# A change to a kernel

A Trainium2 kernel in raw Bass. Each change is traced through the code before it is run; then its result is given, and at the end why.

## The inputs

From the reference program:

~~~python
kernel_name = 'mk_flamingo_gated_d1_seqx_r8_c08aa6'
~~~

The reference program's inputs, by name, type and shape:

~~~text
x: float32 [128, 64, 128]
ctx_1024: float32 [128, 64, 128]
g_xattn: float32 [1]
g_ffn: float32 [1]
L0_ffn_router_w: float32 [8, 128]
L0_ffn_experts_bias: float32 [8]
L0_ffn_w1: float32 [8, 128, 256]
L0_ffn_w3: float32 [8, 128, 256]
L0_ffn_w2: float32 [8, 256, 128]
L0_ffn_sw1: float32 [1, 128, 256]
L0_ffn_sw3: float32 [1, 128, 256]
L0_ffn_sw2: float32 [1, 256, 128]
~~~

## The kernel

This version passes the check below. Parts that the changes do not touch are left out, as marked.

~~~python
import concourse.bass as bass
from concourse import mybir
from contextlib import ExitStack
def gated_attention_moe(nc, x, ctx_in, g_xattn, g_ffn, router_w, experts_bias, w1, w3, w2, sw1, sw3, sw2, out):
    fp32 = mybir.dt.float32
    bf16 = mybir.dt.bfloat16
    i32 = mybir.dt.int32
    ALU = mybir.AluOpType
    ACT = mybir.ActivationFunctionType
    X = mybir.AxisListType.X
    P = 128
    B, S, D = x.shape
    NH = 16
    HD = D // NH
    E, _, H = w1.shape
    HC = H // P
    K = 2
    T = 8
    CHUNK = T * P
    CHUNKS = B * S // CHUNK
    TOKEN_WORDS = CHUNK * D
    SCALE = float(HD) ** -0.5
    EPS = 1e-5
    NEG = -1e30
    ROUTED = K * T + E - 1
    HEAD = 3
    TAIL = ROUTED - HEAD
    BLOCKS = ROUTED + T
    FIRST = T + HEAD
    CAND = E * T
    SPARE = E - 1
    REGION = (CAND + SPARE) * P
    XR, YR = 6, 4
    XSLOTS = [len(range(j, ROUTED, XR)) for j in range(XR)]
    SLOTS = [len(range(j, ROUTED, YR)) for j in range(YR)]
    TURN, DOWN = 2, 3
    AHEAD = 2
    FETCH = 5
    LEAD = 12
    GATHERED = 7
    WIDTH = [(NH - g) * HD for g in range(NH)]
    START = [T * sum(WIDTH[:g]) for g in range(NH)]
    PAIRS = T * sum(WIDTH)
    POOL_DIAGS = [g for g in range(NH) if g in (1, 3, 5, 7, 9, 11, 13, 15)]
    DVE_DIAGS = [g for g in range(NH) if g not in POOL_DIAGS]
    PV_COST = 1.2
    QK_AFTER = 2
    def diagonal(g):
        return T * WIDTH[g] / 960 + .06
    FINISH = [("att", "dve", 1, 1.2), ("x1", "dve", 2, 1.3), ("ln2a", "dve", 3, 2.2), ("ln2b0", "act", 6, 0),
              ("ln2b1", "act", 7, 0), ("turn0", "pe", 7, .5), ("turned0", "act", 7, 0), ("turn1", "pe", 8, .5),
              ("turned1", "act", 8, 0), ("logit", "pe", 9, .3), ("top1", "dve", 10, 1.7), ("top2", "dve", 11, 1.7),
              ("rank", "pe", 12, .5), ("pos", "dve", 13, 1.9), ("seq", "pe", 14, .1), ("hit", "dve", 15, .5),
              ("table", "pe", 16, .1), ("tab", "dve", 17, .2)]
    ATTEND = [(("score", g), diagonal(g), 0) for g in DVE_DIAGS + POOL_DIAGS]
    ATTEND += [((name, half), 1.15, 0) for name in ("max", "sub") for half in range(2)]
    ATTEND += [("exp", 0, 0), ("ln1a", 2.2, 0), (("sum", 0), 1.4, 0), (("sum", 1), 1.4, 0)]
    for g in range(NH):
        ATTEND += [(("pv", g), diagonal(g), PV_COST * diagonal(g))]
        if QK_AFTER <= g < QK_AFTER + len(DVE_DIAGS):
            early = DVE_DIAGS[g - QK_AFTER]
            ATTEND += [(("qk", early), diagonal(early), 0)]
    NEXT = ["ln1a"] + [("qk", g) for g in DVE_DIAGS]
    FINISH_DVE = [name for name, engine, _, _ in FINISH if engine == "dve"] + ["share"]
    FINISH_PE = [name for name, engine, _, _ in FINISH if engine == "pe"]
    ATTEND_UNITS = [name for name, _, _ in ATTEND if name != "exp"]
    COMBINE = [(("comb", t), 1.1) for t in range(0, T, 2)]
    def places(blocks, lead, finishes, attends, nexts, combines):
        blocks = [("", 0, 0)] * lead + blocks
        steps = len(blocks) + DOWN if blocks else 1
        at = {}
        spare_dve = [.35 * (lead <= k < len(blocks)) + .27 * (0 <= k - DOWN < len(blocks) and blocks[k - DOWN][0] == "s")
                     for k in range(steps)]
        spare_pe = [.86 * (lead <= k < len(blocks)) + .22 * (lead <= k - TURN < len(blocks)) + .43 * (lead <= k - DOWN < len(blocks)) +
                    .11 * is_routed(blocks, k + AHEAD) for k in range(steps)]
        for name, engine, turn, cost in FINISH if finishes else []:
            turn = min(turn, steps - 1)
            at[name] = turn
            if engine == "dve":
                spare_dve[turn] += cost
            elif engine == "pe":
                spare_pe[turn] += cost
        for n, (name, cost) in enumerate(COMBINE if combines else []):
            at[name] = min(TAIL + GATHERED + 2 * n, steps - 1)
            spare_dve[at[name]] += cost
        if attends:
            for pace in range(100, 10000, 5):
                k, place, dve, pe = 0, {}, 0.0, 0.0
                units = [u for u in ATTEND if nexts or u[0] not in NEXT]
                for name, cd, cp in units:
                    first = place["ln1a"] + 4 if name[0] == "qk" else at["ln2b1"] if name == "ln1a" and finishes else 0
                    while k < min(first, steps - 1) or max(dve + spare_dve[k] + cd / 2, pe + spare_pe[k] + cp / 2) > pace / 100:
                        dve = max(dve + spare_dve[k] - pace / 100, 0.0)
                        pe = max(pe + spare_pe[k] - pace / 100, 0.0)
                        k += 1
                        if k >= steps:
                            break
                    if k >= steps:
                        break
                    place[name] = k
                    dve += cd
                    pe += cp
                if len(place) == len(units):
                    break
            at.update(place)
            if nexts:
                at["ln1b0"] = min(at["ln1a"] + 2, steps - 1)
                at["ln1b1"] = min(at["ln1a"] + 3, steps - 1)
        if finishes:
            at["dexp"] = max(at["exp"], at["top2"]) if attends else at["pos"]
            at["share"] = max(at["dexp"] + 1, at["pos"]) if steps > 1 else 0
        return at
    def blocks_of(m, full=True):
        tail = [("r", 2, r) for r in range(HEAD, ROUTED)] if full else []
        head = ROUTED if m == CHUNKS else HEAD
        return tail + [("s", 1, t) for t in range(T)] + [("r", 1, r) for r in range(head)]
    def is_routed(blocks, k):
        return 0 <= k < len(blocks) and blocks[k][0] == "r"
    def copies(blocks, k):
        return 0 <= k - TURN < len(blocks) or is_routed(blocks, k + AHEAD)
    def copies_of(blocks):
        return sum(copies(blocks, k) for k in range(-AHEAD, len(blocks) + TURN))
    class Step:
        def __init__(self, i, h):
            self.i, self.h = i, h
            self.m = 2 * i + h
            m = self.m
            self.fixed = isinstance(m, int)
            early = self.fixed and m < 2
            self.attends = not self.fixed or m < CHUNKS
            self.blocks = [] if self.fixed and m in (-1, 0, CHUNKS + 1) else blocks_of(m if self.fixed else 2, not early)
            self.steps = len(self.blocks) + DOWN if self.blocks else 1
            self.combines = not early
            self.finishes = not self.fixed or 1 <= m <= CHUNKS
            self.nexts = not self.fixed or m < CHUNKS - 1
            self.lead = LEAD if self.fixed and m == 1 else 0
            self.at = places(self.blocks, self.lead, self.finishes, self.attends, self.nexts,
                             self.combines and not (self.fixed and m > CHUNKS))
            self.norm1 = 0 if self.fixed and m < 0 else 2 * m + 1
            self.buf1 = 0 if self.fixed and m < 0 else 1
            self.norm2 = 2 * m if self.attends else 2 * m - 1
            self.buf2 = 0 if self.attends else 1
            self.n0 = 0 if early else FIRST + (m - 2) * BLOCKS
            self.r0 = 0 if early else HEAD + (m - 2) * ROUTED
            self.s0 = 0 if early else (m - 1) * T
            self.c0 = 0 if early else copies_of(blocks_of(1, False)) + (m - 2) * copies_of(blocks_of(2))
        def units(self, k, names):
            return [u for u in names if self.at.get(u) == k]
        def chunk(self, back):
            return self.m - back
        def parity(self, back):
            return (self.h - back) % 2
        def order(self, back):
            return self.i + (self.h - back - self.parity(back)) // 2
        def copies_through(self, k):
            return self.c0 + sum(copies(self.blocks, j) for j in range(-AHEAD, k + 1))
        def routed_before(self, k):
            return self.r0 + sum(b[0] == "r" for b in self.blocks[:k])
        def shared_before(self, k):
            return self.s0 + sum(b[0] == "s" for b in self.blocks[:k])
    def need(eng, sem, count):
        if not isinstance(count, int) or count > 0:
            eng.wait_ge(sem, count)
    x_f = x.rearrange("b s d -> (b s d)")
    c_f = ctx_in.rearrange("b s d -> (b s d)")
    o_f = out.rearrange("b s d -> (b s d)")
    rows_in = nc.dram_tensor("rows_in", [2 * REGION, D], fp32, kind="Internal").ap()
    rows_out = nc.dram_tensor("rows_out", [2 * REGION, D], fp32, kind="Internal").ap()
    def tokens(flat, at):
        return flat[bass.ds(at, TOKEN_WORDS)].rearrange("(p t d) -> p t d", p=P, t=T)
    stack = ExitStack()
    with stack:
        def sb(name, shape, dt=fp32):
            return stack.enter_context(nc.sbuf_tensor(name, shape, dt))
        def pb(name, shape):
            return stack.enter_context(nc.psum_tensor(name, shape, fp32))
        def sem(name):
            return stack.enter_context(nc.semaphore(name))
        w13 = sb("w13", [P, E + 1, 2 * H])
        w2s = sb("w2s", [P, E + 1, HC * D])
        rw = sb("rw", [E, D])
        rwT = sb("rwT", [P, E])
        bias = sb("bias", [P, E])
        rev = sb("rev", [P, E])
        region = sb("region", [P, 2, E])
        ident = sb("ident", [P, P])
        below = sb("below", [P, P], bf16)
        ones = sb("ones", [P, P], bf16)
        mhalf = sb("mhalf", [P, T])
        eps = sb("eps", [P, T])
        zero = sb("zero", [P, K * T])
        pause = sb("pause", [P, 1])
        pause2 = sb("pause2", [P, 1])
        pause3 = sb("pause3", [P, 1])
        hold = sb("hold", [P, 1])
        num = sb("num", [P, ROUTED])
        owner = sb("owner", [P, E])
        fills = sb("fills", [P, 1])
        cand = sb("cand", [P, 2], bf16)
        candf = sb("candf", [P, 2])
        empty = sb("empty", [P, D])
        gate = sb("gate", [P, 2])
        tg = sb("tg", [P, 2])
        xt = sb("xt", [P, 2, T, D])
        ct = sb("ct", [P, 2, T, D])
        stats = sb("stats", [P, T, 6])
        mv = sb("mv", [P, T, 2])
        ve = sb("ve", [P, T])
        nmean = sb("nmean", [P, T])
        rstd = sb("rstd", [P, 2, T])
        shift = sb("shift", [P, 2, T])
        minus = sb("minus", [P, T])
        xn1 = sb("xn1", [P, T, D])
        prod = sb("prod", [P, PAIRS])
        pv = sb("pv", [P, PAIRS])
        sc = sb("sc", [P, T, NH, NH])
        ex = sb("ex", [P, T, NH, NH])
        mx = sb("mx", [P, T, NH])
        sm = sb("sm", [P, T, NH])
        rs = sb("rs", [P, T, NH])
        att = sb("att", [P, T, D])
        x1 = sb("x1", [P, 2, T, D])
        xn2 = sb("xn2", [P, T, D])
        xnT = sb("xnT", [P, T, P])
        lg = sb("lg", [P, T, E])
        lg2 = sb("lg2", [P, T, E])
# ... lines 227 to 262 left out
        LOGIT = ps_l[:, 0:T * E].rearrange("p (t e) -> p t e", t=T)
        RANK = ps_l[:, T * E:2 * T * E].rearrange("p (t e) -> p t e", t=T)
        COUNT = ps_l[:, 2 * T * E:2 * T * E + E]
        SEQ = ps_l[:, 2 * T * E + E:2 * T * E + E + 1]
        TABLE = ps_l[0:1, 256:256 + 2 * ROUTED]
        names = ("small w cst ident0 ident gates tanh rwt rwtc fill in0 in1 stats mv ve rstd nm shift xn qkp qkd pause pause2 "
                 "score mx sub exp sum rs pv o att x1 xnt xntc logit route d dexp cw mask rank pos posi used "
                 "seqp hit tabp tab sc0 sc1 gu sil eo et y xt turned yev sh part comb out hold pause3").split()
        s = {n: sem("s_" + n) for n in names}
# ... lines 272 to 276 left out
        def diag(buf, g):
            return buf[:, START[g]:START[g] + T * WIDTH[g]]
        def tiled(ap, n):
            return ap.rearrange("p (t w) -> p t w", t=n)
        def paired(ap):
            return ap.rearrange("p (t q d) -> p t q d", t=T, d=HD)
        def by_head(ap):
            return ap.rearrange("p t (q d) -> p t q d", d=HD)
        block = stack.enter_context(nc.Block())
        @block.sync
        def _(sp):
            def load(at, h):
                sp.dma_start(xt[:, h], tokens(x_f, at)).then_inc(s_in[h], 16)
                sp.dma_start(ct[:, h], tokens(c_f, at)).then_inc(s_in[h], 16)
            load(0, 0)
            sp.dma_start(rw[:], router_w).then_inc(s["small"], 16)
# ... lines 293 to 309 left out
            def known(*counts):
                return [c if isinstance(c, int) else sp.to_reg(c) for c in counts]
            def step(st, more):
                blocks = st.blocks
                rows = {}
                def fetch(k):
# ... lines 316 to 319 left out
                    made, scattered, turned = known(chunk + 1 if st.fixed else 1, 16 * K * T * (st.order(back) + 1),
                                                    ROUTED * chunk + (r - XR + 1 if r >= XR else 0) + 1)
                    if r == 0 and st.fixed:
                        sp.wait_ge(s["tab"], made)
                    row = sp.value_load(table[0:1, par, r:r + 1], min_val=0, max_val=CAND + SPARE - 1)
# ... lines 325 to 328 left out
                def store(k):
# ... lines 330 to 336 left out
                    if r == 0:
                        need(sp, s["comb"], combined)
                    if r == ROUTED - 1 and not st.fixed:
                        sp.wait_ge(s["tab"], made_next)
                    sp.dma_start(rows_out[bass.ds(row, P), :], yr[:, j]).then_inc(s_ys[par][j], 16)
                for k in range(FETCH):
                    if k < len(blocks):
                        fetch(k)
                for k in range(st.steps):
                    if k == (0 if st.lead else 3) and more:
                        at = (st.m + 1) * TOKEN_WORDS
                        done, = known(st.m)
                        sp.wait_ge(s["x1"], done)
                        load(at, st.parity(1))
                    if k + FETCH < len(blocks):
                        fetch(k + FETCH)
                    if 0 <= k - DOWN < len(blocks):
                        store(k - DOWN)
            step(Step(0, 1), True)
# ... lines 356 to 362 left out
        def _(pool):
# ... lines 364 to 383 left out
            nc.gpsimd.affine_select(out=ident[:], in_=ident[:], compare_op=ALU.not_equal, fill=1.0, base=0,
                                    pattern=[[-1, P]], channel_multiplier=1).then_inc(s["ident"], 1)
            nc.gpsimd.affine_select(out=below[:], in_=below[:], compare_op=ALU.is_ge, fill=0.0, base=-1,
                                    pattern=[[1, P]], channel_multiplier=-1).then_inc(s["ident"], 1)
            nc.gpsimd.affine_select(out=owner[:], in_=owner[:], compare_op=ALU.is_ge, fill=0.0, base=0,
                                    pattern=[[-T, E]], channel_multiplier=1).then_inc(s["ident"], 1)
            pool.wait_ge(s["ident"], 3)
            nc.gpsimd.affine_select(out=owner[:], in_=owner[:], compare_op=ALU.is_ge, fill=0.0, base=T - 1,
                                    pattern=[[T, E]], channel_multiplier=-1).then_inc(s["ident"], 1)
            pool.wait_ge(s["cst"], 11)
            def inv_std(n, buf):
                pool.wait_ge(s["mv"], T * (n + 1))
                need(pool, s["shift"], n)
                need(pool, s["xn"], T * (n - 1))
                nc.gpsimd.tensor_tensor(ve[:], mv[:, :, 1], eps[:], ALU.add).then_inc(s["ve"], 1)
                nc.gpsimd.tensor_tensor(nmean[:], mv[:, :, 0], minus[:], ALU.mult).then_inc(s["nm"], 1)
                pool.wait_ge(s["ve"], n + 1)
                nc.gpsimd.tensor_tensor(rstd[:, buf], ve[:], mhalf[:], ALU.pow).then_inc(s["rstd"], 1)
                pool.wait_ge(s["nm"], n + 1)
                pool.wait_ge(s["rstd"], n + 1)
                nc.gpsimd.tensor_tensor(shift[:, buf], nmean[:], rstd[:, buf], ALU.mult).then_inc(s["shift"], 1)
            def products(st, diags):
                m = st.m
                if diags[0] == POOL_DIAGS[0]:
                    pool.wait_ge(s["xn"], T * (2 * m if not st.fixed or m > 0 else 1))
                    need(pool, s["score"], NH * m)
                for g in diags:
                    nc.gpsimd.tensor_tensor(tiled(diag(prod, g), T), xn1[:, :, g * HD:],
                                            ct[:, st.h, :, 0:WIDTH[g]], ALU.mult).then_inc(s["qkp"], 1)
            def scatter(st):
                par, c = st.parity(1), st.chunk(1)
                if st.fixed and c == 0:
                    pool.wait_ge(s["fill"], 32)
                pool.wait_ge(s["pos"], c + 1)
                pool.wait_ge(s["comb"], T * (c - 1) + 1) if not isinstance(c, int) or c > 0 else None
                pool.wait_ge(s["xt"], ROUTED * (c - 1) + 1) if not isinstance(c, int) or c > 0 else None
                nc.gpsimd.tensor_tensor(idx[:, par], pos[:], zeroi[:], ALU.add).then_inc(s["posi"], 1)
                pool.wait_ge(s["posi"], c + 1)
                nc.gpsimd.tensor_tensor(pause[:], zero[:, 0:1], zero[:, 1:2], ALU.add).then_inc(s["pause"], 1)
                for k in range(K):
                    for t in range(T):
                        pool.indirect_dma_start(
                            rows_in, bass.IndirectOffsetOnAxis(ap=idx[:, par, k * T + t:k * T + t + 1], axis=0),
                            xn2[:, t], None).then_inc(s_sc[par], 16)
            def gather(st):
                par, c = st.parity(2), st.chunk(2)
                pool.wait_ge(s["out"], 16 * (c + 1))
                for j in range(YR):
                    pool.wait_ge(s_ys[par][j], 16 * SLOTS[j] * (st.order(2) + 1))
                if st.fixed:
                    pool.wait_ge(s["pause2"], c)
                nc.gpsimd.tensor_tensor(pause2[:], zero[:, 0:1], zero[:, 1:2], ALU.add).then_inc(s["pause2"], 1)
                for t in range(T):
                    for k, dst in ((0, ya), (1, yb)):
                        pool.indirect_dma_start(
                            dst[:, t], None, rows_out,
                            bass.IndirectOffsetOnAxis(ap=idx[:, par, k * T + t:k * T + t + 1], axis=0))\
                            .then_inc(s_ga[t], 16)
            def step(st):
                if st.attends:
                    products(st, POOL_DIAGS[:2])
                if st.finishes:
                    inv_std(st.norm2, st.buf2)
                if st.attends:
                    products(st, POOL_DIAGS[2:])
                if st.nexts:
                    inv_std(st.norm1, st.buf1)
                if st.finishes:
                    scatter(st)
                if st.combines:
                    gather(st)
            inv_std(0, 0)
            step(Step(0, 0))
            step(Step(0, 1))
            with pool.Fori(1, CHUNKS // 2 - 1) as i:
                for h in range(2):
                    step(Step(i, h))
            step(Step(CHUNKS // 2 - 1, 0))
            step(Step(CHUNKS // 2 - 1, 1))
            step(Step(CHUNKS // 2, 0))
            step(Step(CHUNKS // 2, 1))
        @block.vector
        def _(dve):
            nc.vector.memset(sc[:], NEG).then_inc(s["route"], 1)
            nc.vector.memset(seq[:], 0.0).then_inc(s["comb"], 1)
            dve.wait_ge(s["cst"], 11)
            dve.wait_ge(s["ident"], 4)
            dve.wait_ge(s["comb"], 1)
            nc.vector.tensor_tensor(cnt[:], owner[:], rev[:], ALU.mult).then_inc(s["route"], 1)
            dve.wait_ge(s["route"], 2)
            nc.vector.reduce_sum(cnt1[:], cnt[:], X).then_inc(s["route"], 1)
            dve.wait_ge(s["route"], 3)
            nc.vector.tensor_scalar(candf[:, 1:2], cnt1[:], -1.0, float(E), ALU.mult, ALU.add).then_inc(s["route"], 1)
            dve.wait_ge(s["route"], 4)
            nc.vector.tensor_copy(cand[:], candf[:]).then_inc(s["route"], 1)
            nc.vector.tensor_scalar(usedf[:], candf[:, 1:2], float(-T * P), None, ALU.mult).then_inc(s["route"], 1)
            dve.wait_ge(s["route"], 6)
            nc.vector.scalar_tensor_tensor(fills[:], candf[:, 0:1], float(P), usedf[:], ALU.mult, ALU.add)\
                .then_inc(s["route"], 1)
            nc.vector.reduce_sum(cnt1[:], owner[:], X).then_inc(s["route"], 1)
            dve.wait_ge(s["route"], 8)
            nc.vector.scalar_tensor_tensor(usedf[:], fills[:], 1.0, cnt1[:], ALU.add, ALU.mult).then_inc(s["route"], 1)
            dve.wait_ge(s["route"], 9)
            nc.vector.tensor_scalar(fills[:], usedf[:], -1.0, None, ALU.add).then_inc(s["route"], 1)
            dve.wait_ge(s["route"], 10)
            R0 = 10
            dve.wait_ge(s["tanh"], 1)
            dve.wait_ge(s["small"], 32)
            def norm_stats(src, n):
                for t in range(T):
                    nc.vector.bn_stats(stats[:, t, :], src[:, t, :]).then_inc(s["stats"], 1)
                dve.wait_ge(s["stats"], T * (n + 1))
                need(dve, s["shift"], n)
                nc.vector.memset(hold[:], 0.0).then_inc(s["hold"], 1)
                for t in range(T):
                    nc.vector.bn_aggr(mv[:, t, :], stats[:, t, :]).then_inc(s["mv"], 1)
            def over_e(ap):
                return ap.unsqueeze(2).broadcast_to([P, T, E])
            LINKS = 20
            def attend(st, unit):
                m, h = st.m, st.h
                ch = ct[:, h]
                nh = st.parity(-1)
                name, g = unit if isinstance(unit, tuple) else (unit, None)
                part = slice(g * T // 2, (g + 1) * T // 2) if name in ("max", "sub", "sum") else None
                if name == "ln1a":
                    dve.wait_ge(s_in[nh], 32 * (st.order(-1) + 1))
                    norm_stats(xt[:, nh], st.norm1)
                elif name == "qk":
                    if g == DVE_DIAGS[0]:
                        dve.wait_ge(s["xn"], T * (st.norm1 + 1))
                    nc.vector.tensor_tensor(tiled(diag(prod, g), T), xn1[:, :, g * HD:], ct[:, nh, :, 0:WIDTH[g]],
                                            ALU.mult).then_inc(s["qkd"], 1)
                elif name == "score":
                    if g in DVE_DIAGS:
                        dve.wait_ge(s["qkd"], len(DVE_DIAGS) * m + DVE_DIAGS.index(g) + 1)
                    else:
                        dve.wait_ge(s["qkp"], len(POOL_DIAGS) * m + POOL_DIAGS.index(g) + 1)
                    nc.vector.tensor_reduce(sc[:, :, g:NH, g], paired(diag(prod, g)), X, ALU.add).then_inc(s["score"], 1)
                elif name == "max":
                    dve.wait_ge(s["score"], NH * (m + 1))
                    nc.vector.reduce_max(mx[:, part], sc[:, part], X).then_inc(s["mx"], 1)
                elif name == "sub":
                    dve.wait_ge(s["mx"], 2 * m + g + 1)
                    nc.vector.tensor_tensor(ex[:, part], sc[:, part], mx[:, part].unsqueeze(3).broadcast_to([P, T // 2, NH, NH]),
                                            ALU.subtract).then_inc(s["sub"], 1)
                elif name == "sum":
                    dve.wait_ge(s["exp"], 2 * m + g + 1)
                    nc.vector.reduce_sum(sm[:, part], ex[:, part], X).then_inc(s["sum"], 1)
                    dve.wait_ge(s["sum"], 2 * m + g + 1)
                    nc.vector.reciprocal(rs[:, part], sm[:, part]).then_inc(s["rs"], 1)
                elif name == "pv":
                    if g == 0:
                        need(dve, s["o"], m)
                        dve.wait_ge(s["exp"], 2 * m + 2)
                    nc.vector.tensor_tensor(paired(diag(pv, g)), by_head(ch)[:, :, 0:NH - g, :],
                                            ex[:, :, g:NH, g].unsqueeze(3).broadcast_to([P, T, NH - g, HD]),
                                            ALU.mult).then_inc(s["pv"], 1)
            def finish(st, unit):
                c, h = st.chunk(1), st.parity(1)
                base = R0 + LINKS * c
                def link(ins, n):
                    ins.then_inc(s["route"], 1)
                    dve.wait_ge(s["route"], base + n)
                def top(k, src):
                    link(nc.vector.reduce_max(m12[:, k], src[:], X), 2 + 6 * k)
                    link(nc.vector.tensor_tensor(eq[:], src[:], over_e(m12[:, k]), ALU.is_equal), 3 + 6 * k)
                    link(nc.vector.tensor_tensor(key[:], eq[:], rev[:].unsqueeze(1).broadcast_to([P, T, E]), ALU.mult), 4 + 6 * k)
                    link(nc.vector.reduce_max(kk[:, k], key[:], X), 5 + 6 * k)
                    link(nc.vector.tensor_tensor(oh[:, k], key[:], over_e(kk[:, k]), ALU.is_equal), 6 + 6 * k)
                if unit == "att":
                    dve.wait_ge(s["rs"], 2 * c + 2)
                    dve.wait_ge(s["o"], c + 1)
                    nc.vector.tensor_tensor(by_head(att[:]), by_head(ps_o[:]),
                                            rs[:].unsqueeze(3).broadcast_to([P, T, NH, HD]), ALU.mult).then_inc(s["att"], 1)
                elif unit == "x1":
                    dve.wait_ge(s["att"], c + 1)
                    nc.vector.scalar_tensor_tensor(x1[:, h], att[:], tg[:, 0:1], xt[:, h], ALU.mult, ALU.add)\
                        .then_inc(s["x1"], 1)
                elif unit == "ln2a":
                    dve.wait_ge(s["x1"], c + 1)
                    nc.vector.memset(hold[:], 0.0).then_inc(s["hold"], 1)
                    norm_stats(x1[:, h], st.norm2)
                elif unit == "top1":
                    dve.wait_ge(s["logit"], c + 1)
                    link(nc.vector.tensor_tensor(lg[:], LOGIT, bias[:].unsqueeze(1).broadcast_to([P, T, E]), ALU.add), 1)
                    top(0, lg)
                elif unit == "top2":
                    link(nc.vector.scalar_tensor_tensor(lg2[:], oh[:, 0], NEG, lg[:], ALU.mult, ALU.add), 7)
                    top(1, lg2)
                    nc.vector.tensor_tensor(mask[:], oh[:, 0], oh[:, 1], ALU.add).then_inc(s["mask"], 1)
                    nc.vector.tensor_tensor(dd[:, 0], m12[:, 1], m12[:, 0], ALU.subtract).then_inc(s["d"], 1)
                elif unit == "pos":
                    dve.wait_ge(s["rank"], c + 1)
                    link(nc.vector.tensor_tensor(posf[:], RANK, region[:, h].unsqueeze(1).broadcast_to([P, T, E]), ALU.add), 13)
                    link(nc.vector.tensor_tensor(posm[:, 0], posf[:], oh[:, 0], ALU.mult), 14)
                    link(nc.vector.tensor_tensor(posm[:, 1], posf[:], oh[:, 1], ALU.mult), 15)
                    need(dve, s["posi"], c)
                    link(nc.vector.reduce_sum(posr[:], posm[:].rearrange("p k t e -> p (k t) e"), X), 16)
                    nc.vector.tensor_copy(pos[:], posr[:]).then_inc(s["pos"], 1)
                    link(nc.vector.tensor_tensor(cnt[:], COUNT, owner[:], ALU.mult), 17)
                    link(nc.vector.reduce_sum(cnt1[:], cnt[:], X), 18)
                    link(nc.vector.tensor_tensor(usedf[:], cnt1[:], fills[:], ALU.is_gt), 19)
                    nc.vector.tensor_copy(used[:], usedf[:]).then_inc(s["used"], 1)
                elif unit == "hit":
                    dve.wait_ge(s["seqp"], c + 1)
                    link(nc.vector.tensor_copy(seq[:], SEQ), 20)
                    nc.vector.tensor_scalar(hit[:], num[:], seq[:], usedf[:], ALU.is_equal, ALU.mult).then_inc(s["hit"], 1)
                elif unit == "tab":
                    dve.wait_ge(s["tabp"], c + 1)
                    nc.vector.tensor_copy(table[0:1, h], TABLE).then_inc(s["tab"], 1)
                elif unit == "share":
                    dve.wait_ge(s["dexp"], c + 1)
                    nc.vector.tensor_scalar(dd[:, 2], dd[:, 1], 1.0, None, ALU.add).then_inc(s["cw"], 1)
                    dve.wait_ge(s["cw"], 4 * c + 1)
                    nc.vector.reciprocal(share[:, 0], dd[:, 2]).then_inc(s["cw"], 1)
                    dve.wait_ge(s["cw"], 4 * c + 2)
                    nc.vector.tensor_tensor(share[:, 1], share[:, 0], dd[:, 1], ALU.mult).then_inc(s["cw"], 1)
                    dve.wait_ge(s["cw"], 4 * c + 3)
                    nc.vector.tensor_scalar(cw[:, h], share[:], tg[:, 1:2], None, ALU.mult).then_inc(s["cw"], 1)
            def expert(st, k):
                blocks = st.blocks
                if 0 <= k < len(blocks):
                    n = st.n0 + k
                    dve.wait_ge(s["sil"], n + 1)
                    need(dve, s["et"], n - 2 if k >= 3 else st.n0)
                    nc.vector.tensor_tensor(eo[:, k % 3], sil[:, k % 2], ps_g[k % 2][:, H:], ALU.mult).then_inc(s["eo"], 1)
                j = k - DOWN
                if 0 <= j < len(blocks) and blocks[j][0] == "s":
                    t = blocks[j][2]
                    par = st.parity(1)
                    dve.wait_ge(s["y"], st.n0 + j + 1)
                    nc.vector.scalar_tensor_tensor(xo[:, par, t], ps_y[j % 2][:, 0:D], tg[:, 1:2], x1[:, par, t],
                                                   ALU.mult, ALU.add).then_inc(s["sh"], 1)
            def combine(st, t0):
                par, c = st.parity(2), st.chunk(2)
                dve.wait_ge(s["cw"], 4 * (c + 1))
                for t in (t0, t0 + 1):
                    dve.wait_ge(s_ga[t], 32 * (c + 1))
                    nc.vector.scalar_tensor_tensor(ya[:, t], ya[:, t], cw[:, par, 0, t:t + 1], xo[:, par, t],
                                                   ALU.mult, ALU.add).then_inc(s["part"], 1)
                for t in (t0, t0 + 1):
                    dve.wait_ge(s["part"], T * c + t + 1)
                    nc.vector.scalar_tensor_tensor(ya[:, t], yb[:, t], cw[:, par, 1, t:t + 1], ya[:, t],
                                                   ALU.mult, ALU.add).then_inc(s["comb"], 1)
            def step(st):
                for k in range(st.lead + st.steps):
                    expert(st, k - st.lead)
                    for unit in st.units(k, FINISH_DVE):
                        finish(st, unit)
                    for unit in st.units(k, ATTEND_UNITS):
                        attend(st, unit)
                    for unit, _ in COMBINE:
                        if st.at.get(unit) == k:
                            combine(st, unit[1])
                if st.combines and not st.attends and st.m == CHUNKS + 1:
                    for t in range(0, T, 2):
                        combine(st, t)
            for unit in NEXT:
                attend(Step(-1, 1), unit)
            step(Step(0, 0))
            step(Step(0, 1))
            with dve.Fori(1, CHUNKS // 2 - 1) as i:
                for h in range(2):
                    step(Step(i, h))
            step(Step(CHUNKS // 2 - 1, 0))
            step(Step(CHUNKS // 2 - 1, 1))
            step(Step(CHUNKS // 2, 0))
            step(Step(CHUNKS // 2, 1))
        @block.scalar
        def _(act):
# ... lines 655 to 661 left out
            def normalise(src, dst, n, buf, half):
                act.wait_ge(s["shift"], n + 1)
                for t in range(half * T // 2, (half + 1) * T // 2):
                    nc.scalar.activation(dst[:, t], src[:, t], ACT.Identity, bias=shift[:, buf, t:t + 1],
                                         scale=rstd[:, buf, t:t + 1]).then_inc(s["xn"], 1)
            def attend(st, unit):
                m = st.m
                if unit in ("ln1b0", "ln1b1"):
                    need(act, s["qkp"], len(POOL_DIAGS) * (m + 1))
                    need(act, s["qkd"], len(DVE_DIAGS) * (m + 1))
                    normalise(xt[:, st.parity(-1)], xn1, st.norm1, st.buf1, unit == "ln1b1")
                elif unit == "exp":
                    for half in range(2):
                        act.wait_ge(s["sub"], 2 * m + half + 1)
                        part = slice(half * T // 2, (half + 1) * T // 2)
                        nc.scalar.activation(ex[:, part], ex[:, part], ACT.Exp, scale=SCALE).then_inc(s["exp"], 1)
            def finish(st, unit):
                c, back = st.chunk(1), 1
                if unit in ("ln2b0", "ln2b1"):
                    if not st.fixed or c > 0:
                        act.wait_ge(s_sc[st.parity(back + 1)], 16 * K * T * (st.order(back + 1) + 1))
                        act.wait_ge(s["xnt"], T * c)
                    normalise(x1[:, st.parity(back)], xn2, st.norm2, st.buf2, unit == "ln2b1")
                elif unit in ("turned0", "turned1"):
                    half = int(unit == "turned1")
                    need(act, s["gu"], st.n0)
                    act.wait_ge(s["xnt"], T * c + T // 2 * (half + 1))
                    nc.scalar.copy(xnT[:, half * T // 2:(half + 1) * T // 2], ps_x[:]).then_inc(s["xntc"], 1)
                elif unit == "dexp":
                    act.wait_ge(s["d"], c + 1)
                    nc.scalar.activation(dd[:, 1], dd[:, 0], ACT.Exp).then_inc(s["dexp"], 1)
            def result(st):
                c = st.chunk(2)
                at = c * TOKEN_WORDS
                at = at if st.fixed else act.snap(at)
                act.wait_ge(s["comb"], T * (c + 1) + 1)
                act.dma_start(tokens(o_f, at), ya[:]).then_inc(s["out"], 16)
            def expert(st, k):
                blocks = st.blocks
                if 0 <= k < len(blocks):
                    n = st.n0 + k
                    act.wait_ge(s["gu"], n + 1)
                    need(act, s["eo"], n - 1 if k >= 2 else st.n0)
                    nc.scalar.activation(sil[:, k % 2], ps_g[k % 2][:, 0:H], ACT.Silu).then_inc(s["sil"], 1)
                if copies(blocks, k):
                    first, last = HC * P, HC * P
                    if 0 <= k - TURN < len(blocks):
                        act.wait_ge(s["et"], st.n0 + k - TURN + 1)
                        first = 0
                    if is_routed(blocks, k + AHEAD):
                        act.wait_ge(s["xt"], st.routed_before(k + AHEAD) + 2)
                        last += P
                    need(act, s["gu"], st.n0 + min(max(k, 0), len(blocks)))
                    need(act, s["y"], st.n0 + max(k - DOWN - 1, 0))
                    nc.scalar.copy(turned[:, k % 3, first:last], ps_e[:, first:last]).then_inc(s["turned"], 1)
                j = k - DOWN
                if 0 <= j < len(blocks) and blocks[j][0] == "r":
                    _, back, r = blocks[j]
                    par = st.parity(back)
# ... lines 721 to 726 left out
            def step(st):
                for k in range(-AHEAD if st.blocks else 0, st.lead + st.steps):
                    expert(st, k - st.lead)
                    for unit in st.units(k, ["ln2b0", "ln2b1", "turned0", "turned1"]):
                        finish(st, unit)
                    for unit in st.units(k, ["exp"]):
                        attend(st, unit)
                    for unit in st.units(k, ["dexp"]):
# ... lines 735 to 752 left out
        def _(pe):
# ... lines 754 to 759 left out
            def attend(st, g):
                m = st.m
                if g == 0:
                    need(pe, s["att"], m)
                pe.wait_ge(s["pv"], NH * m + g + 1)
                half = T // 2
                for n in range(2):
                    last = nc.tensor.matmul(ps_o[:, n * half:(n + 1) * half, g * HD:], ident[:],
                                            tiled(diag(pv, g), T)[:, n * half:(n + 1) * half, :],
                                            start=(g == 0), stop=(g == NH - 1))
                if g == NH - 1:
                    last.then_inc(s["o"], 1)
            def finish(st, unit):
                c = st.chunk(1)
                if unit in ("turn0", "turn1"):
# ... lines 775 to 778 left out
                    for t in range(half * T // 2, (half + 1) * T // 2):
                        nc.tensor.transpose(ps_x[:, t % (T // 2)], xn2[:, t, :], ident[:]).then_inc(s["xnt"], 1)
                elif unit == "logit":
                    pe.wait_ge(s["xntc"], 2 * c + 2)
                    for t in range(T):
                        last = nc.tensor.matmul(LOGIT[:, t], xnT[:, t], rwT[:], start=True, stop=True)
                    last.then_inc(s["logit"], 1)
                elif unit == "rank":
                    pe.wait_ge(s["mask"], c + 1)
                    nc.tensor.matmul(RANK, below[:], mask[:], start=True, stop=False)
# ... lines 789 to 792 left out
                    last.then_inc(s["rank"], 1)
                elif unit == "seq":
                    pe.wait_ge(s["used"], c + 1)
                    nc.tensor.matmul(SEQ, below[:], used[:], start=True, stop=True).then_inc(s["seqp"], 1)
                elif unit == "table":
                    pe.wait_ge(s["hit"], c + 1)
                    for n in range(2):
# ... lines 800 to 802 left out
            def step(st):
                blocks = st.blocks
                which = {}
                def turn_rows(k):
                    _, back, r = blocks[k]
                    q = st.routed_before(k)
                    j = r % XR
                    pe.wait_ge(s_xl[j], 16 * (XSLOTS[j] * st.chunk(back) + r // XR + 1))
                    nc.tensor.transpose(ps_e[:, HC * P:], xr[:, j], ident[:]).then_inc(s["xt"], 1)
                def look_up(k):
                    _, back, r = blocks[k]
                    which[k] = pe.value_load(table[0:1, st.parity(back), ROUTED + r:ROUTED + r + 1], min_val=0, max_val=E)
                def weights(buf, k):
                    return buf[:, E] if blocks[k][0] == "s" else buf[:, bass.ds(which[k], 1)]
                def up(k):
                    n = st.n0 + k
                    if blocks[k][0] == "s":
                        rows = xnT[:, blocks[k][2]]
                        pe.wait_ge(s["xntc"], 2 * st.m)
                    else:
                        rows = turned[:, (k - AHEAD) % 3, HC * P:]
                        pe.wait_ge(s["turned"], st.copies_through(k - AHEAD))
                    need(pe, s["eo"], n - 1 if k >= 2 else st.n0)
                    if k + 1 < len(blocks) and blocks[k + 1][0] == "r" and blocks[k + 1][2] == 0:
                        pe.wait_ge(s["tab"], st.chunk(blocks[k + 1][1]) + 1)
                    nc.tensor.matmul(ps_g[k % 2][:], rows, weights(w13, k), start=True, stop=True).then_inc(s["gu"], 1)
                def turn(k):
                    n = st.n0 + k
                    pe.wait_ge(s["eo"], n + 1)
                    for c in range(HC):
                        last = nc.tensor.transpose(ps_e[:, c * P:(c + 1) * P], eo[:, k % 3, c * P:(c + 1) * P], ident[:])
                    last.then_inc(s["et"], 1)
# ... lines 835 to 851 left out
                for turn_no in range(-AHEAD if blocks else 0, st.lead + st.steps):
                    k = turn_no - st.lead
                    if 0 <= k < len(blocks):
                        up(k)
                    if k >= -1 and is_routed(blocks, k + 1):
                        look_up(k + 1)
                    if 0 <= k - DOWN < len(blocks):
                        down(k - DOWN)
                        which.pop(k - DOWN, None)
                    if copies(blocks, k):
                        need(pe, s["turned"], st.copies_through(k - 1))
                    if 0 <= k - TURN < len(blocks):
                        turn(k - TURN)
                    if is_routed(blocks, k + AHEAD):
                        turn_rows(k + AHEAD)
                    for unit in ATTEND_UNITS:
                        if unit[0] == "pv" and unit in st.at and min(st.at[unit] + 1, st.lead + st.steps - 1) == turn_no:
                            attend(st, unit[1])
                    for unit in st.units(turn_no, FINISH_PE):
# ... lines 871 to 880 left out
_INS = ["x", "ctx_1024", "g_xattn", "g_ffn", "L0_ffn_router_w", "L0_ffn_experts_bias", "L0_ffn_w1", "L0_ffn_w3",
        "L0_ffn_w2", "L0_ffn_sw1", "L0_ffn_sw3", "L0_ffn_sw2"]
def kernel(**inputs):
# ... lines 884 to 889 left out
    for name in _INS:
        a = _np.ascontiguousarray(inputs[name])
        arrays[f"in_{name}"] = a
        args.append(nc.dram_tensor(f"in_{name}", a.shape, _mybir.dt.from_np(a.dtype), kind="ExternalInput").ap())
    shape = inputs["x"].shape
    args.append(nc.dram_tensor("out_0", shape, _mybir.dt.float32, kind="ExternalOutput").ap())
# ... lines 896 to 899 left out
~~~

## The check

Each version is built for the chip and then run in the instruction-level simulator with its race detector on. The run must end, and the outputs must be finite and agree with the reference within bounds. A version can fail by a data race, a semaphore race, a deadlock, NaN or inf, wrong values, a read of memory that it has not written, or a refusal by the build. The simulator fills memory that was never written with NaN and refuses most reads of bytes that still belong to an earlier tile.

## Change 1, to the kernel above

~~~diff
--- before.py
+++ after.py
@@ -43,8 +43,8 @@
     PAIRS = T * sum(WIDTH)
     POOL_DIAGS = [g for g in range(NH) if g in (1, 3, 5, 7, 9, 11, 13, 15)]
     DVE_DIAGS = [g for g in range(NH) if g not in POOL_DIAGS]
-    PV_COST = 1.2
-    QK_AFTER = 2
+    PV_COST = 1.45
+    QK_AFTER = 3
     def diagonal(g):
         return T * WIDTH[g] / 960 + .06
     FINISH = [("att", "dve", 1, 1.2), ("x1", "dve", 2, 1.3), ("ln2a", "dve", 3, 2.2), ("ln2b0", "act", 6, 0),
@@ -52,15 +52,15 @@
               ("turned1", "act", 8, 0), ("logit", "pe", 9, .3), ("top1", "dve", 10, 1.7), ("top2", "dve", 11, 1.7),
               ("rank", "pe", 12, .5), ("pos", "dve", 13, 1.9), ("seq", "pe", 14, .1), ("hit", "dve", 15, .5),
               ("table", "pe", 16, .1), ("tab", "dve", 17, .2)]
-    ATTEND = [(("score", g), diagonal(g), 0) for g in DVE_DIAGS + POOL_DIAGS]
+    ATTEND = [(("score", g), diagonal(g), 0) for g in POOL_DIAGS]
     ATTEND += [((name, half), 1.15, 0) for name in ("max", "sub") for half in range(2)]
     ATTEND += [("exp", 0, 0), ("ln1a", 2.2, 0), (("sum", 0), 1.4, 0), (("sum", 1), 1.4, 0)]
     for g in range(NH):
         ATTEND += [(("pv", g), diagonal(g), PV_COST * diagonal(g))]
         if QK_AFTER <= g < QK_AFTER + len(DVE_DIAGS):
             early = DVE_DIAGS[g - QK_AFTER]
-            ATTEND += [(("qk", early), diagonal(early), 0)]
-    NEXT = ["ln1a"] + [("qk", g) for g in DVE_DIAGS]
+            ATTEND += [(("qk", early), diagonal(early), 0), (("score", early), diagonal(early), 0)]
+    NEXT = ["ln1a"] + [(name, g) for g in DVE_DIAGS for name in ("qk", "score")]
     FINISH_DVE = [name for name, engine, _, _ in FINISH if engine == "dve"] + ["share"]
     FINISH_PE = [name for name, engine, _, _ in FINISH if engine == "pe"]
     ATTEND_UNITS = [name for name, _, _ in ATTEND if name != "exp"]
@@ -516,7 +516,7 @@
                                             ALU.mult).then_inc(s["qkd"], 1)
                 elif name == "score":
                     if g in DVE_DIAGS:
-                        dve.wait_ge(s["qkd"], len(DVE_DIAGS) * m + DVE_DIAGS.index(g) + 1)
+                        dve.wait_ge(s["qkd"], len(DVE_DIAGS) * (m + 1) + DVE_DIAGS.index(g) + 1)
                     else:
                         dve.wait_ge(s["qkp"], len(POOL_DIAGS) * m + POOL_DIAGS.index(g) + 1)
                     nc.vector.tensor_reduce(sc[:, :, g:NH, g], paired(diag(prod, g)), X, ALU.add).then_inc(s["score"], 1)
~~~

### Trace

1. Hunks, in order.
 - Hunk 1: `PV_COST` 1.45, `QK_AFTER` 3. The placement in `places` depends on them.
 - Hunk 2: `ATTEND` now opens with the `POOL_DIAGS` scores. Each even diagonal's score follows its `qk`, and both are in `NEXT`. Touched: `sc`, `prod`, `s["score"]`, and the turns given to the units of `ATTEND` and to those derived from them (`ln1b0`, `ln1b1`, `dexp`, `share`).
 - Hunk 3: an even diagonal's score waits for `qkd` at 8(m+1)+index+1.

2. Does the new `qkd` count fit? The prologue `Step(-1, 1)` has m = -1, so the waits are 1..8 against increments 1..8. In m=0 they are 9..16. With `nexts` false, `u[0] not in NEXT` drops both names. `QK_AFTER` 3 covers g = 3..10, which places all eight. The count fits.

3. Does `s["score"]` still mean what its waiters need? Prologue 8, chunk 0's odd diagonals reach 16, early scores reach 24, chunk 1's odd diagonals reach 32. `max` waits for 16(m+1): 16, then 32, so all sixteen columns are in. Pool's `need(pool, s["score"], NH * m)` before overwriting odd `prod` is met just when the previous odd scores are done. Both hold.

4. Does an early score overwrite `sc` while chunk m's `sub` reads it? It comes after `pv` 0, which has `dve.wait_ge(s["exp"], 2 * m + 2)`. `exp` waits for `sub`, and `sub` for `max`. The reads are finished. The prologue score follows `dve.wait_ge(s["route"], 10)`, which includes the memset of `sc`. No race there.

5. Are the odd scores now asked for too soon? Pool's `step` issues `products(st, POOL_DIAGS[:2])`, then `inv_std(st.norm2, st.buf2)`, then `products(st, POOL_DIAGS[2:])`. `inv_std` opens with `pool.wait_ge(s["mv"], T * (n + 1))`. So diagonal 5 (third of the odd ones) is produced only after the statistics of `ln2a`, which `FINISH` puts on DVE turn 3. A score of diagonal 5 on an earlier DVE turn would close a cycle. The placement decides.

6. Placement for m=1, `Step(0, 1)`: `finishes` and `attends` are true, `lead` is 12, blocks are 12+8+3 = 23, so `steps` is 26. D is 128: `xr` rows are transposed into the P-wide `ps_e` and `rwT` contracts over P. HD = 8, and `WIDTH` for g = 1, 3, 5 is 120, 104, 88, so the costs are 1.06, .927, .793.
 The vector load sets a floor on the pace. All attend units sum to about 34.9 (odd scores 4.75, even scores 5.28, `qk` 5.28, `max`/`sub` 4.6, `ln1a` 2.2, `sum` 2.8, `pv` 10.0). Finish costs add 10.7 and block spare 6.0, giving about 51.6 over 26 turns. A pace well below 1.9 cannot place them all.

7. Walk with pace p of at least 1.9. Turn 0: `spare_dve[0]` is 0, because .35 applies only from `lead`. Score 1: .53, placed. Score 3: 1.06+.46 = 1.52, placed; `dve` = 1.99. Score 5: 1.99+.40 = 2.38. If p is at least 2.4 it is placed on turn 0. Otherwise turn 1 starts with at most .09, spare is 1.2 (`att`), and .09+1.2+.40 = 1.69 is within p, so it is placed on turn 1. For every admissible pace it lands on turn 0 or 1, before turn 3.

8. Values at that point. DVE's `score` of 5 waits for `qkp` at 8·1+2+1 = 11. Pool has given 8 in chunk 0 and 2 in chunk 1: 10. Pool stands in `inv_std(2, 0)` waiting for `mv` at 24. `mv` has 8 from the prologue and 8 from chunk 0's `ln1a`: 16. The other 8 come from `ln2a` on turn 3 of the same DVE program, behind the blocked wait. No other printed line increments `mv` or `qkp`.

9. Did the old order escape this? Eight even scores (about 5.3 of work) came first, and with `att`, `x1` and `ln2a` on turns 1 to 3 they pushed the odd ones past turn 3. The even scores hid the dependency, and the diff moved them away.

10. Remaining check: PE takes `pv` one turn after DVE and never gets that far in chunk 1. Parts of `finish`, `expert`, `store`, `down` and `step` are left out, but the two waits of the cycle are in printed lines. The Trainium skill's hang page names an unsatisfiable set of semaphore waits as a usual cause of a kernel hang, which describes this cycle.

11. Weighing: counts, reuse of `sc` and operands are sound. The cycle between the vector engine's score of diagonal 5 and Pool's `inv_std` in m=1 is met on every schedule. The forecast is a hang in the second step.

Verdict before the run: it deadlocks (chance of passing: 4 in 100).

### Result

The version deadlocked.

~~~text
DeadlockException: Deadlock detected!
simulate(): machine quiescent with 37 timeline(s) still parked — deadlock:
  core 0 I-3198: parked on SemWait { wait: SyncWait { sync_type: semaphore, id: 113, ant_name: Some("s_mv"), wait_mode: sem_ge_imm, wait_value: Some(24), wait_reg: None }, receive_overhead_ns: 8 }
  core 0 I-4237: parked on SemWait { wait: SyncWait { sync_type: semaphore, id: 119, ant_name: Some("s_qkp"), wait_mode: sem_ge_imm, wait_value: Some(11), wait_reg: None }, receive_overhead_ns: 7 }
  core 0 I-6452: parked on SemWait { wait: SyncWait { sync_type: semaphore, id: 117, ant_name: Some("s_shift"), wait_mode: sem_ge_imm, wait_value: Some(3), wait_reg: None }, receive_overhead_ns: 8 }
[cut]
~~~

## Trying a fix

Steps 5, 7 and 8 found it: I-3198 is Pool at `s_mv` 24, I-4237 DVE at `s_qkp` 11, and I-6452, at `s_shift` 3, waits downstream. The message is cut. This repair keeps scores after `POOL_DIAGS[:2]` behind `ln2a`; `places` does that without moving even scores back.

~~~diff
--- before.py
+++ after.py
@@ -90,4 +90,6 @@
                 for name, cd, cp in units:
                     first = place["ln1a"] + 4 if name[0] == "qk" else at["ln2b1"] if name == "ln1a" and finishes else 0
+                    if finishes and name[0] == "score" and name[1] in POOL_DIAGS[2:]:
+                        first = at["ln2a"]
                     while k < min(first, steps - 1) or max(dve + spare_dve[k] + cd / 2, pe + spare_pe[k] + cp / 2) > pace / 100:
                         dve = max(dve + spare_dve[k] - pace / 100, 0.0)
~~~

The vector `step` runs `finish` before `attend` on a turn, so a score of diagonal 5 on the turn of `ln2a` follows its eight `mv` increments. Pool then passes `inv_std` and produces the third odd diagonal. Scores 1 and 3 need only products issued before that wait. No semaphore count changes. The floor shifts later units, so a hidden cycle near the last turns, through left-out lines, is the remaining risk; it weighs little. Chance of passing: 85 in 100.

The patched version passed the check.

The run confirms the floor at `first = at["ln2a"]`: in each step that finishes and attends, `finish` precedes `attend` on that turn, so no more order is added than the cycle needs. It cures the fault and keeps the early even scores. It gives up placing odd scores after 1 and 3 on turns 0 to 2. The split of `POOL_DIAGS` at 2 now stands in Pool's `step` and in `places`, and both must move together. The patched version was not run on a chip.

## Why change 1 failed

The deciding rule is in the code: two in-order streams deadlock when each waits for an increment that stands behind the other's blocked wait. Before the change, about 5.3 of even scores at the front of `ATTEND` kept diagonal 5 behind `ln2a`; that was pacing, and no rule enforced it. A chip would hang too: the Trainium skill's page on hangs names unsatisfiable waits.

The trace in hindsight. The forecast was right, and steps 5 to 8 decided it. The sums recount: 34.9+10.7+6.0 = 51.6 over 26 turns, 1.06+.927 = 1.99, 2.38 for score 5 on turn 0, and at most 1.69 on turn 1. Step 6 counts `qk` and even scores, so it takes `nexts` as true for m=1. `CHUNKS` follows from printed lines, 128·64 // 1024 = 8, so m=1 is below `CHUNKS - 1` and `nexts` is true. The result fits a placement of this score before `ln2a`. Steps 3 and 4, on `score` counts and reuse of `sc`, were not tested past the blocked waits in the failing version; the pass of the patched version, which keeps the new even scores, fits them. No second fault showed.

To carry over. When a change reorders units that a cost model places on one engine, check each unit's wait against the other engine's program order: here a score of `POOL_DIAGS[2:]` must not be placed before the `ln2a` that lets Pool produce its input.
